# A change to a kernel

A Trainium2 kernel in Tile for eight cores. Each change is traced through the code before it is run; then its result is given, and at the end why.

## The inputs

From the reference program:

~~~python
kernel_name = 'mk_macaron_d1_jaxref_r8_b66e17'
~~~

The reference program's inputs, by name, type and shape, before any split over the cores:

~~~text
L0_attn_x: bfloat16 [4, 512, 128]
L0_attn_ln1_g: bfloat16 [128]
L0_attn_ln1_b: bfloat16 [128]
L0_attn_wq: bfloat16 [128, 128]
L0_attn_wk: bfloat16 [128, 128]
L0_attn_wv: bfloat16 [128, 128]
L0_attn_wo: bfloat16 [128, 128]
L0_attn_ln2_g: bfloat16 [128]
L0_attn_ln2_b: bfloat16 [128]
L0_attn_w1: bfloat16 [128, 512]
L0_attn_w2: bfloat16 [512, 128]
L0_ffn_router_W: bfloat16 [128, 8]
L0_ffn_router_b: bfloat16 [8]
L0_ffn_W1: bfloat16 [8, 128, 512]
L0_ffn_b1: bfloat16 [8, 512]
L0_ffn_W2: bfloat16 [8, 512, 128]
L0_ffn_b2: bfloat16 [8, 128]
~~~

## The kernel

This version passes the check below.

~~~python
from concourse import mybir, bass
from concourse.libnrt import PhysicalAddress, logical_to_physical_core_id, get_dma_mask_from_physical
BF = mybir.dt.bfloat16
F32 = mybir.dt.float32
U32 = mybir.dt.uint32
I8 = mybir.dt.int8
ALU = mybir.AluOpType
ACT = mybir.ActivationFunctionType
AX = mybir.AxisListType
POOL = mybir.EngineType.Pool
D, E, FF, H, T = 128, 8, 512, 16, 128
EPS = 1e-5
MAX_TRICK = (0, 2, 4, 6, 7)
def input_shard_spec():
    return {"L0_attn_x": ("core_a", ("core_b", "hbm"), None)}
def _phys(arm, rank):
    lg = arm.logical - arm.logical % 8 + rank
    return logical_to_physical_core_id(lg, arm.node_id_4, trn_type="TRN2")
def _transfer(src, dst, core, mask, sem):
    pa = PhysicalAddress.from_phys(core)
    return bass.RemoteDMATransfer(
        dma_engine_mask=mask, srcs=[src],
        dsts=[bass.Dst(dst, rid=pa.rid, pnc=pa.pnc, write_sem=sem.sem)])
def send_group(cc, arm, src, dst, ranks, sem, per):
    ps = _phys(arm, arm.logical % 8)
    taken, out = 0, []
    for r in ranks:
        pd = _phys(arm, r)
        free = get_dma_mask_from_physical(ps, pd) & ~taken
        mine = [e for e in range(16) if free >> e & 1][:per]
        assert len(mine) == per
        m = sum(1 << e for e in mine)
        taken |= m
        out.append(_transfer(src, dst, pd, m, sem))
    cc.remote_dma_fused(out)
def send_home(cc, arm, src, dst, sem):
    r = arm.logical % 8
    if r == 0:
        return
    ps, pd = _phys(arm, r), _phys(arm, 0)
    legal = [e for e in range(16) if get_dma_mask_from_physical(ps, pd) >> e & 1]
    m = sum(1 << legal[(2 * r + k) % len(legal)] for k in (0, 1))
    cc.remote_dma_fused([_transfer(src, dst, pd, m, sem),
                         _transfer(src, dst, ps, 0xFFFF & ~m, sem)])
def kernel(tc, ins, outs):
    nc = tc.nc
    x, out = ins["L0_attn_x"], outs[0]
    I = {k[3:]: v for k, v in ins.items()}
    with (
        tc.sbuf_pool(name="const", bufs=1) as cp,
        tc.sbuf_pool(name="work", bufs=2) as wp,
        tc.psum_pool(name="pz", bufs=2) as pz,
        tc.psum_pool(name="py", bufs=2) as py,
        tc.psum_pool(name="pm", bufs=4) as pm,
    ):
        xb = cp.tile([T, 2, D], BF, name="xb")
        w1 = cp.tile([D, E, FF], BF, name="w1")
        w2 = cp.tile([128, E, 4, D], BF, name="w2")
        w1d = I["ffn_W1"].rearrange("e d f -> d e f")
        w2d = I["ffn_W2"].rearrange("e (p c) d -> p e c d", c=4)
        nc.sync.dma_start(out=xb[:], in_=x.rearrange("b p d -> p b d"))
        rw = cp.tile([D, E], BF, name="rw")
        nc.gpsimd.dma_start(out=rw[:], in_=I["ffn_router_W"][:, :])
        rb = cp.tile([T, E], BF, name="rb")
        nc.gpsimd.dma_start(out=rb[:], in_=I["ffn_router_b"][None, :].broadcast_to([T, E]))
        b1n = cp.tile([E, FF], BF, name="b1n")
        nc.gpsimd.dma_start(out=b1n[:], in_=I["ffn_b1"][:, :])
        b2n = cp.tile([E, D], BF, name="b2n")
        nc.gpsimd.dma_start(out=b2n[:], in_=I["ffn_b2"][:, :])
        for k in range(0, E, 2):
            nc.sync.dma_start(out=w1[:, k:k + 2, :], in_=w1d[:, k:k + 2, :])
            eng = nc.scalar if k < 4 else nc.sync
            eng.dma_start(out=w2[:, k:k + 2], in_=w2d[:, k:k + 2])
        wqkv = cp.tile([D, 3, D], BF, name="wqkv")
        for i, n in enumerate(("wq", "wk", "wv")):
            nc.sync.dma_start(out=wqkv[:, i, :], in_=I["attn_" + n][:, :])
        lnp = cp.tile([4, D], BF, name="lnp")
        for i, n in enumerate(("ln1_g", "ln1_b", "ln2_g", "ln2_b")):
            nc.sync.dma_start(out=lnp[i:i + 1, :], in_=I["attn_" + n][None, :])
        wo = cp.tile([D, D], BF, name="wo")
        nc.sync.dma_start(out=wo[:], in_=I["attn_wo"][:, :])
        aw1 = cp.tile([D, FF], BF, name="aw1")
        nc.sync.dma_start(out=aw1[:], in_=I["attn_w1"][:, :])
        aw2 = cp.tile([128, 4, D], BF, name="aw2")
        nc.sync.dma_start(out=aw2[:], in_=I["attn_w2"].rearrange("(p c) d -> p c d", c=4))
        ident = cp.tile([128, 128], BF, name="ident")
        nc.gpsimd.memset(ident[:], 0.0)
        nc.gpsimd.affine_select(out=ident[:], in_=ident[:], compare_op=ALU.not_equal, fill=1.0,
                                base=0, pattern=[[-1, 128]], channel_multiplier=1)
        nhalf = cp.tile([128, 2], F32, name="nhalf")
        nc.vector.memset(nhalf[:], -0.5)
        iota8 = cp.tile([T, E], F32, name="iota8")
        nc.gpsimd.iota(iota8[:], pattern=[[1, E]], base=0, channel_multiplier=0,
                       allow_small_or_imprecise_dtypes=True)
        hm = cp.tile([128, H], F32, name="hm")
        nc.gpsimd.memset(hm[:], 1.0)
        nc.gpsimd.affine_select(out=hm[:], in_=hm[:], compare_op=ALU.is_ge, fill=0.0,
                                base=0, pattern=[[-8, H]], channel_multiplier=1)
        nc.gpsimd.affine_select(out=hm[:], in_=hm[:], compare_op=ALU.is_ge, fill=0.0,
                                base=7, pattern=[[8, H]], channel_multiplier=-1)
        mask = cp.tile([128, D + H], F32, name="mask")
        nc.vector.tensor_copy(out=mask[:, 0:D].rearrange("p (h e) -> p h e", e=8),
                              in_=hm[:].unsqueeze(2).broadcast_to([128, H, 8]))
        nc.vector.tensor_copy(out=mask[:, D:], in_=hm[:])
        b1t_ps = pm.tile([128, 4, E], BF, name="b1t_ps", tag="m")
        for c in range(4):
            nc.tensor.transpose(out=b1t_ps[:, c, :], in_=b1n[:, c::4], identity=ident[:E, :E])
        b1t = cp.tile([128, E, 4], F32, name="b1t")
        nc.vector.tensor_copy(out=b1t[:].rearrange("p e c -> p c e"), in_=b1t_ps[:])
        nb1 = cp.tile([128, E, 4], BF, name="nb1")
        nc.vector.tensor_scalar(out=nb1[:], in0=b1t[:], scalar1=-1.0, scalar2=None, op0=ALU.mult)
        b1pad = cp.tile([128, len(MAX_TRICK), 4, E], BF, name="b1pad")
        nc.gpsimd.memset(b1pad[:], 0.0)
        for i, e in enumerate(MAX_TRICK):
            nc.vector.tensor_copy(out=b1pad[:, i, :, e], in_=b1t[:, e, :])
        lnp_ps = pm.tile([128, 4], BF, name="lnp_ps", tag="m")
        nc.tensor.transpose(out=lnp_ps[:], in_=lnp[:], identity=ident[:4, :4])
        lnT = cp.tile([128, 4], F32, name="lnT")
        nc.vector.tensor_copy(out=lnT[:], in_=lnp_ps[:])
        b2e = cp.tile([E, D], BF, name="b2e")
        kvs = [cp.tile([128, D + H], BF, name=f"kvs{t}") for t in range(2)]
        kvr = [cp.tile([128, 4, D + H], BF, name=f"kvr{t}") for t in range(2)]
        yo = [cp.tile([T, D], BF, name=f"yo{t}") for t in range(2)]
        og = [cp.tile([T, 8, D], BF, name=f"og{t}") for t in range(2)]
        for t in range(2):
            nc.gpsimd.memset(kvr[t][:], 0.0)
            nc.gpsimd.memset(og[t][:], 0.0)
        def rstd_of(t, mv, n, name):
            c = wp.tile([T, 2], F32, name=f"rc_{name}{t}")
            nc.vector.tensor_scalar(out=c[:, 0:1], in0=mv[:, 1:2], scalar1=EPS, scalar2=None, op0=ALU.add)
            if n == 2:
                nc.vector.tensor_scalar(out=c[:, 1:2], in0=mv[:, 1:2], scalar1=1.0 + EPS,
                                        scalar2=EPS * EPS, op0=ALU.mult, op1=ALU.add)
            r = wp.tile([T, 2], F32, name=f"rs_{name}{t}")
            nc.gpsimd.tensor_tensor(out=r[:, 0:n], in0=c[:, 0:n], in1=nhalf[:, 0:n], op=ALU.pow)
            return r
        def stats(t, src, name):
            st = wp.tile([T, 6], F32, name=f"st_{name}{t}")
            nc.vector.bn_stats(out=st[:], in_=src)
            mv = wp.tile([T, 2], F32, name=f"mv_{name}{t}")
            nc.vector.bn_aggr(out=mv[:], in_=st[:])
            return mv
        def norm(t, src, mv, r, dt, name):
            o = wp.tile([T, D], dt, name=f"{name}{t}")
            nc.vector.tensor_scalar(out=o[:], in0=src, scalar1=mv[:, 0:1], scalar2=r,
                                    op0=ALU.subtract, op1=ALU.mult)
            return o
        def transposed(t, src, name):
            ps = pm.tile([128, 128], BF, name=f"tp_{name}{t}", tag="m")
            nc.tensor.transpose(out=ps[:], in_=src[:], identity=ident[:])
            return ps
        def ffn(t, src, which, first):
            mv = stats(t, src, f"f{which}")
            r = rstd_of(t, mv, 1, f"f{which}")
            xn = norm(t, src, mv, r[:, 0:1], BF, f"xn{which}")
            ps = transposed(t, xn, f"xn{which}")
            xT = wp.tile([D, T], BF, name=f"xT{which}{t}")
            nc.vector.tensor_copy(out=xT[:], in_=ps[:])
            lp = pm.tile([T, E], F32, name=f"lp{which}{t}", tag="m")
            nc.tensor.matmul(lp[:], lhsT=xT[:], rhs=rw[:], start=True, stop=True)
            lg = wp.tile([T, E], F32, name=f"lg{which}{t}")
            nc.vector.tensor_tensor(out=lg[:], in0=lp[:], in1=rb[:], op=ALU.add)
            mx = wp.tile([T, 8], F32, name=f"mx{which}{t}")
            nc.vector.max(out=mx[:], in_=lg[:])
            ix = wp.tile([T, 8], U32, name=f"ix{which}{t}")
            nc.vector.max_index(out=ix[:], in_max=mx[:], in_values=lg[:])
            ixf = wp.tile([T, 1], F32, name=f"ixf{which}{t}")
            nc.vector.tensor_copy(out=ixf[:], in_=ix[:, 0:1])
            nm = wp.tile([T, 1], F32, name=f"nm{which}{t}")
            nc.vector.tensor_scalar(out=nm[:], in0=mx[:, 0:1], scalar1=-1.0, scalar2=None, op0=ALU.mult)
            ex = wp.tile([T, E], F32, name=f"ex{which}{t}")
            sm = wp.tile([T, 1], F32, name=f"sm{which}{t}")
            nc.scalar.activation(ex[:], lg[:], ACT.Exp, bias=nm[:], accum_out=sm[:])
            pr = wp.tile([T, 1], F32, name=f"pr{which}{t}")
            nc.vector.reciprocal(out=pr[:], in_=sm[:])
            g = wp.tile([T, E], BF, name=f"g{which}{t}")
            g32 = wp.tile([T, E], F32, name=f"g32{which}{t}")
            nc.vector.tensor_scalar(out=g32[:], in0=iota8[:], scalar1=ixf[:], scalar2=pr[:],
                                    op0=ALU.is_equal, op1=ALU.mult)
            nc.vector.tensor_copy(out=g[:], in_=g32[:])
            gp = pm.tile([E, T], BF, name=f"gp{which}{t}", tag="m")
            nc.tensor.transpose(out=gp[:], in_=g[:], identity=ident[:])
            gT = wp.tile([E, T], BF, name=f"gT{which}{t}")
            nc.vector.tensor_copy(out=gT[:], in_=gp[:])
            acc = pm.tile([T, D], F32, name=f"acc{which}{t}", tag="m")
            if first:
                bp = pm.tile([E, D], F32, name="bp", tag="m")
                nc.tensor.matmul(bp[:], lhsT=ident[:E, :E], rhs=b2n[:], start=True, stop=False)
            for half in range(2):
                y = py.tile([T, 4, D], F32, name=f"y{which}{t}", tag="y")
                for k in range(4):
                    e = half * 4 + k
                    z = pz.tile([128, 4, T], F32, name=f"z{which}{t}", tag="z")
                    for c in range(4):
                        nc.tensor.matmul(z[:, c, :], lhsT=w1[:, e, c::4], rhs=xT[:], start=True, stop=True)
                    h = wp.tile([128, 4, T], BF, name=f"h{which}{t}", tag="h", bufs=3)
                    if e in MAX_TRICK:
                        nc.vector.tensor_tensor(out=h[:], in0=z[:],
                                                in1=nb1[:, e, :].unsqueeze(2).broadcast_to([128, 4, T]),
                                                op=ALU.max)
                    else:
                        for c in range(4):
                            nc.scalar.activation(h[:, c, :], z[:, c, :], ACT.Relu, bias=b1t[:, e, c:c + 1])
                    for c in range(4):
                        nc.tensor.matmul(y[:, k, :], lhsT=h[:, c, :], rhs=w2[:, e, c, :],
                                         start=c == 0, stop=c == 3)
                    if first and e in MAX_TRICK:
                        i = MAX_TRICK.index(e)
                        for c in range(4):
                            nc.tensor.matmul(bp[:], lhsT=b1pad[:, i, c, :], rhs=w2[:, e, c, :],
                                             start=False, stop=e == MAX_TRICK[-1] and c == 3)
                yg = wp.tile([T, 4, D], BF, name=f"yg{which}{t}", tag="yg")
                nc.vector.tensor_tensor(out=yg[:], in0=y[:],
                                        in1=g32[:, half * 4:half * 4 + 4].unsqueeze(2).broadcast_to([T, 4, D]),
                                        op=ALU.mult)
                for k in range(4):
                    nc.tensor.matmul(acc[:], lhsT=ident[:], rhs=yg[:, k, :],
                                     start=half == 0 and k == 0, stop=False)
            if first:
                nc.vector.tensor_copy(out=b2e[:], in_=bp[:])
            nc.tensor.matmul(acc[:], lhsT=gT[:], rhs=b2e[:], start=False, stop=True)
            return acc
        def residual_half(t, acc, base, dt, name, o=None):
            if o is None:
                o = wp.tile([T, D], dt, name=f"{name}{t}")
            nc.vector.scalar_tensor_tensor(out=o[:], in0=acc[:], scalar=0.5, in1=base,
                                           op0=ALU.mult, op1=ALU.add)
            return o
        def attention_kv(t, x1):
            mv = stats(t, x1[:], "a")
            r = rstd_of(t, mv, 2, "a")
            hn = norm(t, x1[:], mv, r[:, 1:2], BF, "hn")
            ps = transposed(t, hn, "hn")
            hT = wp.tile([D, T], BF, name=f"hT{t}")
            nc.vector.tensor_scalar(out=hT[:], in0=ps[:], scalar1=lnT[:, 0:1], scalar2=lnT[:, 1:2],
                                    op0=ALU.mult, op1=ALU.add)
            kv = pm.tile([T, 2, D], F32, name=f"kv{t}", tag="m")
            nc.tensor.matmul(kv[:].rearrange("p a b -> p (a b)"), lhsT=hT[:],
                             rhs=wqkv[:, 1:3, :].rearrange("p a b -> p (a b)"), start=True, stop=True)
            q = pm.tile([D, T], F32, name=f"q{t}", tag="m")
            nc.tensor.matmul(q[:], lhsT=wqkv[:, 0, :], rhs=hT[:], start=True, stop=True)
            def phi(src, name):
                ex = wp.tile([128, 128], F32, name=f"e{name}{t}")
                nc.scalar.activation(ex[:], src, ACT.Exp)
                rl = wp.tile([128, 128], F32, name=f"r{name}{t}")
                nc.vector.tensor_scalar(out=rl[:], in0=src, scalar1=0.0, scalar2=None, op0=ALU.max)
                o = wp.tile([128, 128], BF, name=f"p{name}{t}")
                nc.vector.scalar_tensor_tensor(out=o[:], in0=ex[:], scalar=1.0, in1=rl[:],
                                               op0=ALU.min, op1=ALU.add)
                return o
            pk = phi(kv[:, 0, :], "k")
            ve = wp.tile([T, D + H], BF, name=f"ve{t}")
            nc.gpsimd.memset(ve[:, D:], 1.0)
            nc.scalar.copy(ve[:, :D], kv[:, 1, :])
            kvp = pm.tile([128, D + H], F32, name=f"kvp{t}", tag="m")
            nc.tensor.matmul(kvp[:], lhsT=pk[:], rhs=ve[:], start=True, stop=True)
            nc.vector.tensor_tensor(out=kvs[t][:], in0=kvp[:], in1=mask[:], op=ALU.mult)
            pq = phi(q[:], "q")
            hf = norm(t, x1[:], mv, r[:, 0:1], F32, "hf")
            return pq, hf
        def attention_out(t, pq, hf, x1):
            nd = pm.tile([T, D + H], F32, name=f"nd{t}", tag="m")
            for s in range(4):
                nc.tensor.matmul(nd[:], lhsT=pq[:], rhs=kvr[t][:, s, :], start=s == 0, stop=s == 3)
            den = wp.tile([T, H], F32, name=f"den{t}")
            nc.vector.tensor_scalar(out=den[:], in0=nd[:, D:], scalar1=1e-6, scalar2=None, op0=ALU.add)
            rd = wp.tile([T, H], F32, name=f"rd{t}")
            nc.vector.reciprocal(out=rd[:], in_=den[:])
            at = wp.tile([T, D], BF, name=f"at{t}")
            nc.vector.tensor_tensor(out=at[:].rearrange("p (h e) -> p h e", e=8),
                                    in0=nd[:, :D].rearrange("p (h e) -> p h e", e=8),
                                    in1=rd[:].unsqueeze(2).broadcast_to([T, H, 8]), op=ALU.mult)
            ps = transposed(t, at, "at")
            aT = wp.tile([D, T], BF, name=f"aT{t}")
            nc.vector.tensor_copy(out=aT[:], in_=ps[:])
            wps = pm.tile([T, D], F32, name=f"wops{t}", tag="m")
            nc.tensor.matmul(wps[:], lhsT=aT[:], rhs=wo[:], start=True, stop=True)
            x2 = wp.tile([T, D], F32, name=f"x2{t}")
            nc.vector.tensor_tensor(out=x2[:], in0=wps[:], in1=hf[:], op=ALU.add)
            x12 = wp.tile([T, D], F32, name=f"x12{t}")
            nc.gpsimd.tensor_tensor(out=x12[:], in0=x2[:], in1=x1[:], op=ALU.add)
            mv = stats(t, x2[:], "b")
            r = rstd_of(t, mv, 1, "b")
            hn = norm(t, x2[:], mv, r[:, 0:1], BF, "mn")
            ps = transposed(t, hn, "mn")
            mT = wp.tile([D, T], BF, name=f"mT{t}")
            nc.vector.tensor_scalar(out=mT[:], in0=ps[:], scalar1=lnT[:, 2:3], scalar2=lnT[:, 3:4],
                                    op0=ALU.mult, op1=ALU.add)
            u = pz.tile([128, 4, T], F32, name=f"u{t}", tag="z")
            for c in range(4):
                nc.tensor.matmul(u[:, c, :], lhsT=aw1[:, c::4], rhs=mT[:], start=True, stop=True)
            qi = wp.tile([128, 4, T], I8, name=f"qi{t}")
            ga = wp.tile([128, 4, T], BF, name=f"ga{t}")
            mo = pm.tile([T, D], F32, name=f"mo{t}", tag="m")
            for c in (0, 2):
                nc.vector.tensor_scalar(out=qi[:, c:c + 2, :], in0=u[:, c:c + 2, :], scalar1=10.0, scalar2=None, op0=ALU.mult)
                nc.scalar.activation(ga[:, c:c + 2, :], qi[:, c:c + 2, :], ACT.Gelu_apprx_tanh, scale=0.1)
                for k in (c, c + 1):
                    nc.tensor.matmul(mo[:], lhsT=ga[:, k, :], rhs=aw2[:, k, :], start=k == 0, stop=k == 3)
            x3 = wp.tile([T, D], F32, name=f"x3{t}")
            nc.vector.tensor_tensor(out=x3[:], in0=mo[:], in1=x12[:], op=ALU.add)
            return x3
        with tc.collective(replica_groups=[list(range(8))],
                           shared_outs=[a[:] for a in (*kvr, *og)], sems=4) as cc:
            sems = cc.sems
            def exchange(t):
                for arm in tc.SwitchCoreId([POOL]):
                    r = arm.logical % 8
                    g = r // 4 * 4
                    send_group(cc, arm, kvs[t][:], kvr[t][:, r - g, :], range(g, g + 4), sems[t], 4)
                cc.wait_inc(sems[t], 16, acquire=[kvr[t][:]])
            def gather(t):
                for arm in tc.SwitchCoreId([POOL]):
                    send_home(cc, arm, yo[t][:], og[t][:, arm.logical % 8, :], sems[2 + t])
                cc.wait_inc(sems[2 + t], 14, acquire=[og[t][:]])
                ov = out.rearrange("(g t) (q p) d -> p g t q d", g=2, q=4)
                nc.sync.dma_start(out=ov[:, 0, t, 1:4], in_=og[t][:, 1:4])
                nc.scalar.dma_start(out=ov[:, 1, t], in_=og[t][:, 4:8])
                nc.sync.dma_start(out=ov[:, 0, t, 0:1], in_=yo[t][:].unsqueeze(1))
            x1, pq, hf = [0, 0], [0, 0], [0, 0]
            for t in range(2):
                acc = ffn(t, xb[:, t, :], 0, t == 0)
                x1[t] = residual_half(t, acc, xb[:, t, :], F32, "x1")
                pq[t], hf[t] = attention_kv(t, x1[t])
                exchange(t)
            for t in range(2):
                x3 = attention_out(t, pq[t], hf[t], x1[t])
                acc = ffn(t, x3[:], 1, False)
                residual_half(t, acc, x3[:], BF, "yo", yo[t])
                gather(t)
~~~

## The check

Each version is built for the chip and then run in the instruction-level simulator with its race detector on. The run must end, and the outputs must be finite and agree with the reference within bounds. A version can fail by a data race, a semaphore race, a deadlock, NaN or inf, wrong values, a read of memory that it has not written, or a refusal by the build. The simulator fills memory that was never written with NaN and refuses most reads of bytes that still belong to an earlier tile. Tile gives a tile its slot at its first write; tiles of one tag take their slots in the order in which the code first writes them, while other ready work may be reordered; a deadlock over slots is found when the kernel is built. The race detector takes semaphore waits and drains, with what follows from them, as order. Queue order serves between TensorE's matmuls and transposes, except in the row-tile case below; on another engine it does not order a compute instruction's write after an earlier compute instruction's read, whatever the distance. It also counts as data races, when nothing orders them, two engines on one PSUM bank and 32-partition quadrant, reads included; two matmuls from different row tiles of one tiling mode into one bank and quadrant; and two Pool instructions in which different Q7 cores both read or both write the same 16 partitions, the cores being counted from each operand's start partition. A wait on an engine's compute instruction covers its earlier compute instructions. Most reads of SBUF or PSUM bytes last written under another tensor's name are refused, padding included.

## Change 1, to the kernel above

~~~diff
--- before.py
+++ after.py
@@ -10,7 +10,10 @@
 POOL = mybir.EngineType.Pool
 D, E, FF, H, T = 128, 8, 512, 16, 128
 EPS = 1e-5
-MAX_TRICK = (0, 2, 4, 6, 7)
+LN2 = 0.6931471805599453
+PE = mybir.EngineType.PE
+MODE = "SADASADS"
+NDVE = [{"D": 4, "A": 0, "S": 2}[m] for m in MODE]
 def input_shard_spec():
     return {"L0_attn_x": ("core_a", ("core_b", "hbm"), None)}
 def _phys(arm, rank):
@@ -48,10 +51,10 @@
     I = {k[3:]: v for k, v in ins.items()}
     with (
         tc.sbuf_pool(name="const", bufs=1) as cp,
-        tc.sbuf_pool(name="work", bufs=2) as wp,
-        tc.psum_pool(name="pz", bufs=2) as pz,
+        tc.sbuf_pool(name="work", bufs=1) as wp,
+        tc.psum_pool(name="pz", bufs=4) as pz,
         tc.psum_pool(name="py", bufs=2) as py,
-        tc.psum_pool(name="pm", bufs=4) as pm,
+        tc.psum_pool(name="pm", bufs=8) as pm,
     ):
         xb = cp.tile([T, 2, D], BF, name="xb")
         w1 = cp.tile([D, E, FF], BF, name="w1")
@@ -59,18 +62,18 @@
         w1d = I["ffn_W1"].rearrange("e d f -> d e f")
         w2d = I["ffn_W2"].rearrange("e (p c) d -> p e c d", c=4)
         nc.sync.dma_start(out=xb[:], in_=x.rearrange("b p d -> p b d"))
+        b1n = cp.tile([E, FF], BF, name="b1n")
+        nc.scalar.dma_start(out=b1n[:], in_=I["ffn_b1"][:, :])
         rw = cp.tile([D, E], BF, name="rw")
-        nc.gpsimd.dma_start(out=rw[:], in_=I["ffn_router_W"][:, :])
-        rb = cp.tile([T, E], BF, name="rb")
-        nc.gpsimd.dma_start(out=rb[:], in_=I["ffn_router_b"][None, :].broadcast_to([T, E]))
-        b1n = cp.tile([E, FF], BF, name="b1n")
-        nc.gpsimd.dma_start(out=b1n[:], in_=I["ffn_b1"][:, :])
+        nc.scalar.dma_start(out=rw[:], in_=I["ffn_router_W"][:, :])
+        rb = cp.tile([1, E], BF, name="rb")
         b2n = cp.tile([E, D], BF, name="b2n")
-        nc.gpsimd.dma_start(out=b2n[:], in_=I["ffn_b2"][:, :])
         for k in range(0, E, 2):
             nc.sync.dma_start(out=w1[:, k:k + 2, :], in_=w1d[:, k:k + 2, :])
-            eng = nc.scalar if k < 4 else nc.sync
-            eng.dma_start(out=w2[:, k:k + 2], in_=w2d[:, k:k + 2])
+            if k == 0:
+                nc.scalar.dma_start(out=rb[:], in_=I["ffn_router_b"][None, :])
+            nc.sync.dma_start(out=w2[:, k:k + 2], in_=w2d[:, k:k + 2])
+        nc.sync.dma_start(out=b2n[:], in_=I["ffn_b2"][:, :])
         wqkv = cp.tile([D, 3, D], BF, name="wqkv")
         for i, n in enumerate(("wq", "wk", "wv")):
             nc.sync.dma_start(out=wqkv[:, i, :], in_=I["attn_" + n][:, :])
@@ -83,15 +86,68 @@
         nc.sync.dma_start(out=aw1[:], in_=I["attn_w1"][:, :])
         aw2 = cp.tile([128, 4, D], BF, name="aw2")
         nc.sync.dma_start(out=aw2[:], in_=I["attn_w2"].rearrange("(p c) d -> p c d", c=4))
+        junk = cp.tile([128, 512], BF, name="junk")
+        nc.vector.memset(junk[:], 0.0)
+        warm = py.tile([128, 512], F32, name="warm", tag="y")
+        for _ in range(9):
+            nc.tensor.matmul(warm[:], lhsT=junk[:, 0:128], rhs=junk[:], start=True, stop=True)
         ident = cp.tile([128, 128], BF, name="ident")
         nc.gpsimd.memset(ident[:], 0.0)
         nc.gpsimd.affine_select(out=ident[:], in_=ident[:], compare_op=ALU.not_equal, fill=1.0,
                                 base=0, pattern=[[-1, 128]], channel_multiplier=1)
-        nhalf = cp.tile([128, 2], F32, name="nhalf")
+        one = cp.tile([1, 512], BF, name="one")
+        nc.vector.memset(one[:], 1.0)
+        nhalf = cp.tile([128, 1], F32, name="nhalf")
         nc.vector.memset(nhalf[:], -0.5)
-        iota8 = cp.tile([T, E], F32, name="iota8")
-        nc.gpsimd.iota(iota8[:], pattern=[[1, E]], base=0, channel_multiplier=0,
-                       allow_small_or_imprecise_dtypes=True)
+        neg1 = cp.tile([128, 1], F32, name="neg1")
+        nc.vector.memset(neg1[:], -1.0)
+        iota8 = cp.tile([T, E], U32, name="iota8")
+        nc.gpsimd.iota(iota8[:], pattern=[[1, E]], base=0, channel_multiplier=0)
+        def rstd_of(t, var, eps, name):
+            r = wp.tile([T, 1], F32, name=f"rs_{name}{t}")
+            nc.gpsimd.scalar_tensor_tensor(out=r[:], in0=var, scalar=eps, in1=nhalf[:], op0=ALU.add, op1=ALU.pow)
+            return r
+        def stats(t, src, name):
+            st = wp.tile([T, 6], F32, name=f"st_{name}{t}")
+            nc.vector.bn_stats(out=st[:], in_=src)
+            mv = wp.tile([T, 2], F32, name=f"mv_{name}{t}")
+            nc.vector.bn_aggr(out=mv[:], in_=st[:])
+            return mv
+        def norm(t, src, mv, r, dt, name, eng=None):
+            o = wp.tile([T, D], dt, name=f"{name}{t}")
+            (eng or nc.vector).tensor_scalar(out=o[:], in0=src, scalar1=mv[:, 0:1], scalar2=r[:],
+                                             op0=ALU.subtract, op1=ALU.mult)
+            return o
+        def small(name, dt=F32, p=128, n=128):
+            return pm.tile([p, n], dt, name=name, tag="s", padded_shape=[128, 128 if dt == F32 else 256])
+        def transposed(t, src, name):
+            ps = small(f"tp_{name}{t}", BF)
+            nc.tensor.transpose(out=ps[:], in_=src[:], identity=ident[:])
+            return ps
+        def ffn_in(t, src, which):
+            mv = stats(t, src, f"f{which}")
+            r = rstd_of(t, mv[:, 1:2], EPS, f"f{which}")
+            xn = norm(t, src, mv, r, BF, f"xn{which}")
+            ps = transposed(t, xn, f"xn{which}")
+            xT = wp.tile([D, T], BF, name=f"xT{which}{t}")
+            nc.vector.tensor_copy(out=xT[:], in_=ps[:])
+            return xT
+        xT0 = [ffn_in(t, xb[:, t, :], 0) for t in range(2)]
+        b1t_ps = pm.tile([128, 4, E], BF, name="b1t_ps", tag="s", padded_shape=[128, 4, 64])
+        for c in range(4):
+            nc.tensor.transpose(out=b1t_ps[:, c, :], in_=b1n[:, c::4], identity=ident[:E, :E])
+        b1t = cp.tile([128, E, 4], F32, name="b1t")
+        nc.vector.tensor_copy(out=b1t[:].rearrange("p e c -> p c e"), in_=b1t_ps[:])
+        nb1 = cp.tile([128, E, 4], BF, name="nb1")
+        nc.vector.tensor_scalar(out=nb1[:], in0=b1t[:], scalar1=-1.0, scalar2=None, op0=ALU.mult)
+        eye8 = cp.tile([128, E, E], F32, name="eye8")
+        nc.gpsimd.memset(eye8[:], 0.0)
+        nc.gpsimd.affine_select(out=eye8[:], in_=eye8[:], compare_op=ALU.not_equal, fill=1.0,
+                                base=0, pattern=[[1, E], [-1, E]], channel_multiplier=0)
+        b1pad = cp.tile([128, E, 4, E], BF, name="b1pad")
+        for c in range(4):
+            nc.gpsimd.tensor_tensor(out=b1pad[:, :, c, :], in0=eye8[:],
+                                    in1=b1t[:, :, c].unsqueeze(2).broadcast_to([128, E, E]), op=ALU.mult)
         hm = cp.tile([128, H], F32, name="hm")
         nc.gpsimd.memset(hm[:], 1.0)
         nc.gpsimd.affine_select(out=hm[:], in_=hm[:], compare_op=ALU.is_ge, fill=0.0,
@@ -99,167 +155,120 @@
         nc.gpsimd.affine_select(out=hm[:], in_=hm[:], compare_op=ALU.is_ge, fill=0.0,
                                 base=7, pattern=[[8, H]], channel_multiplier=-1)
         mask = cp.tile([128, D + H], F32, name="mask")
-        nc.vector.tensor_copy(out=mask[:, 0:D].rearrange("p (h e) -> p h e", e=8),
+        nc.gpsimd.tensor_copy(out=mask[:, 0:D].rearrange("p (h e) -> p h e", e=8),
                               in_=hm[:].unsqueeze(2).broadcast_to([128, H, 8]))
-        nc.vector.tensor_copy(out=mask[:, D:], in_=hm[:])
-        b1t_ps = pm.tile([128, 4, E], BF, name="b1t_ps", tag="m")
-        for c in range(4):
-            nc.tensor.transpose(out=b1t_ps[:, c, :], in_=b1n[:, c::4], identity=ident[:E, :E])
-        b1t = cp.tile([128, E, 4], F32, name="b1t")
-        nc.vector.tensor_copy(out=b1t[:].rearrange("p e c -> p c e"), in_=b1t_ps[:])
-        nb1 = cp.tile([128, E, 4], BF, name="nb1")
-        nc.vector.tensor_scalar(out=nb1[:], in0=b1t[:], scalar1=-1.0, scalar2=None, op0=ALU.mult)
-        b1pad = cp.tile([128, len(MAX_TRICK), 4, E], BF, name="b1pad")
-        nc.gpsimd.memset(b1pad[:], 0.0)
-        for i, e in enumerate(MAX_TRICK):
-            nc.vector.tensor_copy(out=b1pad[:, i, :, e], in_=b1t[:, e, :])
-        lnp_ps = pm.tile([128, 4], BF, name="lnp_ps", tag="m")
-        nc.tensor.transpose(out=lnp_ps[:], in_=lnp[:], identity=ident[:4, :4])
+        nc.gpsimd.tensor_copy(out=mask[:, D:], in_=hm[:])
+        b2e = cp.tile([E, D], BF, name="b2e")
         lnT = cp.tile([128, 4], F32, name="lnT")
-        nc.vector.tensor_copy(out=lnT[:], in_=lnp_ps[:])
-        b2e = cp.tile([E, D], BF, name="b2e")
         kvs = [cp.tile([128, D + H], BF, name=f"kvs{t}") for t in range(2)]
         kvr = [cp.tile([128, 4, D + H], BF, name=f"kvr{t}") for t in range(2)]
         yo = [cp.tile([T, D], BF, name=f"yo{t}") for t in range(2)]
         og = [cp.tile([T, 8, D], BF, name=f"og{t}") for t in range(2)]
+        ve = [cp.tile([T, D + H], BF, name=f"ve{t}") for t in range(2)]
         for t in range(2):
             nc.gpsimd.memset(kvr[t][:], 0.0)
+            nc.gpsimd.memset(ve[t][:, D:], 1.0)
+        for t in range(2):
             nc.gpsimd.memset(og[t][:], 0.0)
-        def rstd_of(t, mv, n, name):
-            c = wp.tile([T, 2], F32, name=f"rc_{name}{t}")
-            nc.vector.tensor_scalar(out=c[:, 0:1], in0=mv[:, 1:2], scalar1=EPS, scalar2=None, op0=ALU.add)
-            if n == 2:
-                nc.vector.tensor_scalar(out=c[:, 1:2], in0=mv[:, 1:2], scalar1=1.0 + EPS,
-                                        scalar2=EPS * EPS, op0=ALU.mult, op1=ALU.add)
-            r = wp.tile([T, 2], F32, name=f"rs_{name}{t}")
-            nc.gpsimd.tensor_tensor(out=r[:, 0:n], in0=c[:, 0:n], in1=nhalf[:, 0:n], op=ALU.pow)
-            return r
-        def stats(t, src, name):
-            st = wp.tile([T, 6], F32, name=f"st_{name}{t}")
-            nc.vector.bn_stats(out=st[:], in_=src)
-            mv = wp.tile([T, 2], F32, name=f"mv_{name}{t}")
-            nc.vector.bn_aggr(out=mv[:], in_=st[:])
-            return mv
-        def norm(t, src, mv, r, dt, name):
-            o = wp.tile([T, D], dt, name=f"{name}{t}")
-            nc.vector.tensor_scalar(out=o[:], in0=src, scalar1=mv[:, 0:1], scalar2=r,
-                                    op0=ALU.subtract, op1=ALU.mult)
-            return o
-        def transposed(t, src, name):
-            ps = pm.tile([128, 128], BF, name=f"tp_{name}{t}", tag="m")
-            nc.tensor.transpose(out=ps[:], in_=src[:], identity=ident[:])
-            return ps
-        def ffn(t, src, which, first):
-            mv = stats(t, src, f"f{which}")
-            r = rstd_of(t, mv, 1, f"f{which}")
-            xn = norm(t, src, mv, r[:, 0:1], BF, f"xn{which}")
-            ps = transposed(t, xn, f"xn{which}")
-            xT = wp.tile([D, T], BF, name=f"xT{which}{t}")
-            nc.vector.tensor_copy(out=xT[:], in_=ps[:])
-            lp = pm.tile([T, E], F32, name=f"lp{which}{t}", tag="m")
-            nc.tensor.matmul(lp[:], lhsT=xT[:], rhs=rw[:], start=True, stop=True)
-            lg = wp.tile([T, E], F32, name=f"lg{which}{t}")
-            nc.vector.tensor_tensor(out=lg[:], in0=lp[:], in1=rb[:], op=ALU.add)
-            mx = wp.tile([T, 8], F32, name=f"mx{which}{t}")
-            nc.vector.max(out=mx[:], in_=lg[:])
-            ix = wp.tile([T, 8], U32, name=f"ix{which}{t}")
-            nc.vector.max_index(out=ix[:], in_max=mx[:], in_values=lg[:])
-            ixf = wp.tile([T, 1], F32, name=f"ixf{which}{t}")
-            nc.vector.tensor_copy(out=ixf[:], in_=ix[:, 0:1])
-            nm = wp.tile([T, 1], F32, name=f"nm{which}{t}")
-            nc.vector.tensor_scalar(out=nm[:], in0=mx[:, 0:1], scalar1=-1.0, scalar2=None, op0=ALU.mult)
-            ex = wp.tile([T, E], F32, name=f"ex{which}{t}")
-            sm = wp.tile([T, 1], F32, name=f"sm{which}{t}")
-            nc.scalar.activation(ex[:], lg[:], ACT.Exp, bias=nm[:], accum_out=sm[:])
-            pr = wp.tile([T, 1], F32, name=f"pr{which}{t}")
-            nc.vector.reciprocal(out=pr[:], in_=sm[:])
-            g = wp.tile([T, E], BF, name=f"g{which}{t}")
-            g32 = wp.tile([T, E], F32, name=f"g32{which}{t}")
-            nc.vector.tensor_scalar(out=g32[:], in0=iota8[:], scalar1=ixf[:], scalar2=pr[:],
-                                    op0=ALU.is_equal, op1=ALU.mult)
-            nc.vector.tensor_copy(out=g[:], in_=g32[:])
-            gp = pm.tile([E, T], BF, name=f"gp{which}{t}", tag="m")
-            nc.tensor.transpose(out=gp[:], in_=g[:], identity=ident[:])
-            gT = wp.tile([E, T], BF, name=f"gT{which}{t}")
-            nc.vector.tensor_copy(out=gT[:], in_=gp[:])
-            acc = pm.tile([T, D], F32, name=f"acc{which}{t}", tag="m")
+        def ffn(t, xT, which, first):
+            acc = small(f"acc{which}{t}")
             if first:
-                bp = pm.tile([E, D], F32, name="bp", tag="m")
+                bp = small("bp", p=E)
                 nc.tensor.matmul(bp[:], lhsT=ident[:E, :E], rhs=b2n[:], start=True, stop=False)
             for half in range(2):
-                y = py.tile([T, 4, D], F32, name=f"y{which}{t}", tag="y")
+                y = py.tile([T, 4, D], F32, name=f"y{which}{t}{half}", tag="y")
                 for k in range(4):
                     e = half * 4 + k
-                    z = pz.tile([128, 4, T], F32, name=f"z{which}{t}", tag="z")
+                    z = pz.tile([128, 4, T], F32, name=f"z{which}{t}{e}", tag="z")
                     for c in range(4):
                         nc.tensor.matmul(z[:, c, :], lhsT=w1[:, e, c::4], rhs=xT[:], start=True, stop=True)
-                    h = wp.tile([128, 4, T], BF, name=f"h{which}{t}", tag="h", bufs=3)
-                    if e in MAX_TRICK:
-                        nc.vector.tensor_tensor(out=h[:], in0=z[:],
-                                                in1=nb1[:, e, :].unsqueeze(2).broadcast_to([128, 4, T]),
+                    if e == 0:
+                        lp = small(f"lp{which}{t}", n=E)
+                        nc.tensor.matmul(lp[:], lhsT=xT[:], rhs=rw[:], start=True, stop=False)
+                        nc.tensor.matmul(lp[:], lhsT=one[:, 0:T], rhs=rb[:], start=False, stop=True)
+                        lg = wp.tile([T, E], F32, name=f"lg{which}{t}")
+                        nc.vector.tensor_copy(out=lg[:], in_=lp[:])
+                        mx = wp.tile([T, 8], F32, name=f"mx{which}{t}")
+                        nc.vector.max(out=mx[:], in_=lg[:])
+                        ix = wp.tile([T, 8], U32, name=f"ix{which}{t}")
+                        nc.vector.max_index(out=ix[:], in_max=mx[:], in_values=lg[:])
+                        oh = wp.tile([T, E], BF, name=f"oh{which}{t}")
+                        nc.vector.tensor_tensor(out=oh[:], in0=iota8[:], in1=ix[:, 0:1].broadcast_to([T, E]),
+                                                op=ALU.is_equal)
+                    h = wp.tile([128, 4, T], BF, name=f"h{which}{t}{e}", tag=f"h{t}", bufs=4)
+                    n = NDVE[e]
+                    if n:
+                        nc.vector.tensor_tensor(out=h[:, :n], in0=z[:, :n],
+                                                in1=nb1[:, e, :n].unsqueeze(2).broadcast_to([128, n, T]),
                                                 op=ALU.max)
-                    else:
-                        for c in range(4):
-                            nc.scalar.activation(h[:, c, :], z[:, c, :], ACT.Relu, bias=b1t[:, e, c:c + 1])
+                    for c in range(n, 4):
+                        nc.scalar.activation(h[:, c, :], z[:, c, :], ACT.Relu, bias=b1t[:, e, c:c + 1])
                     for c in range(4):
                         nc.tensor.matmul(y[:, k, :], lhsT=h[:, c, :], rhs=w2[:, e, c, :],
                                          start=c == 0, stop=c == 3)
-                    if first and e in MAX_TRICK:
-                        i = MAX_TRICK.index(e)
-                        for c in range(4):
-                            nc.tensor.matmul(bp[:], lhsT=b1pad[:, i, c, :], rhs=w2[:, e, c, :],
-                                             start=False, stop=e == MAX_TRICK[-1] and c == 3)
-                yg = wp.tile([T, 4, D], BF, name=f"yg{which}{t}", tag="yg")
+                    if first:
+                        for c in range(n):
+                            nc.tensor.matmul(bp[:], lhsT=b1pad[:, e, c, :], rhs=w2[:, e, c, :],
+                                             start=False, stop=e == E - 1 and c == n - 1)
+                yg = wp.tile([T, 4, D], BF, name=f"yg{which}{t}{half}", tag=f"yg{t}", bufs=2)
                 nc.vector.tensor_tensor(out=yg[:], in0=y[:],
-                                        in1=g32[:, half * 4:half * 4 + 4].unsqueeze(2).broadcast_to([T, 4, D]),
+                                        in1=oh[:, half * 4:half * 4 + 4].unsqueeze(2).broadcast_to([T, 4, D]),
                                         op=ALU.mult)
+                if half == 0:
+                    nm = wp.tile([T, 1], F32, name=f"nm{which}{t}")
+                    nc.gpsimd.tensor_scalar(out=nm[:], in0=mx[:, 0:1], scalar1=-1.0, scalar2=LN2,
+                                            op0=ALU.mult, op1=ALU.add)
+                    ex = wp.tile([T, E], F32, name=f"ex{which}{t}")
+                    sm = wp.tile([T, 1], F32, name=f"sm{which}{t}")
+                    nc.scalar.activation(ex[:], lg[:], ACT.Exp, bias=nm[:], accum_out=sm[:])
+                    pr = wp.tile([T, 1], F32, name=f"pr{which}{t}")
+                    nc.vector.reciprocal(out=pr[:], in_=sm[:])
+                    gp = small(f"gp{which}{t}", BF, p=E)
+                    nc.tensor.transpose(out=gp[:], in_=oh[:], identity=ident[:])
+                    gT = wp.tile([E, T], BF, name=f"gT{which}{t}")
+                    nc.vector.tensor_copy(out=gT[:], in_=gp[:])
                 for k in range(4):
                     nc.tensor.matmul(acc[:], lhsT=ident[:], rhs=yg[:, k, :],
                                      start=half == 0 and k == 0, stop=False)
             if first:
                 nc.vector.tensor_copy(out=b2e[:], in_=bp[:])
             nc.tensor.matmul(acc[:], lhsT=gT[:], rhs=b2e[:], start=False, stop=True)
-            return acc
-        def residual_half(t, acc, base, dt, name, o=None):
-            if o is None:
-                o = wp.tile([T, D], dt, name=f"{name}{t}")
-            nc.vector.scalar_tensor_tensor(out=o[:], in0=acc[:], scalar=0.5, in1=base,
+            return acc, pr
+        def residual(t, acc, pr, base, o):
+            nc.vector.scalar_tensor_tensor(out=o[:], in0=acc[:], scalar=pr[:], in1=base,
                                            op0=ALU.mult, op1=ALU.add)
-            return o
         def attention_kv(t, x1):
             mv = stats(t, x1[:], "a")
-            r = rstd_of(t, mv, 2, "a")
-            hn = norm(t, x1[:], mv, r[:, 1:2], BF, "hn")
+            r2 = rstd_of(t, mv[:, 1:2], EPS * EPS / (1.0 + EPS), "a2")
+            hn = norm(t, x1[:], mv, r2, BF, "hn")
             ps = transposed(t, hn, "hn")
             hT = wp.tile([D, T], BF, name=f"hT{t}")
             nc.vector.tensor_scalar(out=hT[:], in0=ps[:], scalar1=lnT[:, 0:1], scalar2=lnT[:, 1:2],
                                     op0=ALU.mult, op1=ALU.add)
-            kv = pm.tile([T, 2, D], F32, name=f"kv{t}", tag="m")
-            nc.tensor.matmul(kv[:].rearrange("p a b -> p (a b)"), lhsT=hT[:],
-                             rhs=wqkv[:, 1:3, :].rearrange("p a b -> p (a b)"), start=True, stop=True)
-            q = pm.tile([D, T], F32, name=f"q{t}", tag="m")
-            nc.tensor.matmul(q[:], lhsT=wqkv[:, 0, :], rhs=hT[:], start=True, stop=True)
+            kv = pz.tile([T, 4, D], F32, name=f"kv{t}", tag="z")
+            nc.tensor.matmul(kv[:, 0, :], lhsT=one[:, 0:128], rhs=one[:, 0:128], start=True, stop=False)
+            nc.tensor.matmul(kv[:, 0, :], lhsT=hT[:], rhs=wqkv[:, 1, :], start=False, stop=True)
+            nc.tensor.matmul(kv[:, 1, :], lhsT=hT[:], rhs=wqkv[:, 2, :], start=True, stop=True)
+            nc.tensor.matmul(kv[:, 2, :], lhsT=one[:, 0:128], rhs=one[:, 0:128], start=True, stop=False)
+            nc.tensor.matmul(kv[:, 2, :], lhsT=wqkv[:, 0, :], rhs=hT[:], start=False, stop=True)
             def phi(src, name):
                 ex = wp.tile([128, 128], F32, name=f"e{name}{t}")
-                nc.scalar.activation(ex[:], src, ACT.Exp)
-                rl = wp.tile([128, 128], F32, name=f"r{name}{t}")
-                nc.vector.tensor_scalar(out=rl[:], in0=src, scalar1=0.0, scalar2=None, op0=ALU.max)
+                nc.scalar.activation(ex[:], src, ACT.Exp, bias=neg1[:])
                 o = wp.tile([128, 128], BF, name=f"p{name}{t}")
-                nc.vector.scalar_tensor_tensor(out=o[:], in0=ex[:], scalar=1.0, in1=rl[:],
-                                               op0=ALU.min, op1=ALU.add)
+                nc.vector.scalar_tensor_tensor(out=o[:], in0=ex[:], scalar=1.0, in1=src,
+                                               op0=ALU.min, op1=ALU.max)
                 return o
             pk = phi(kv[:, 0, :], "k")
-            ve = wp.tile([T, D + H], BF, name=f"ve{t}")
-            nc.gpsimd.memset(ve[:, D:], 1.0)
-            nc.scalar.copy(ve[:, :D], kv[:, 1, :])
-            kvp = pm.tile([128, D + H], F32, name=f"kvp{t}", tag="m")
-            nc.tensor.matmul(kvp[:], lhsT=pk[:], rhs=ve[:], start=True, stop=True)
+            nc.scalar.copy(ve[t][:, :D], kv[:, 1, :])
+            kvp = py.tile([128, D + H], F32, name=f"kvp{t}", tag="y", padded_shape=[128, 512])
+            nc.tensor.matmul(kvp[:], lhsT=pk[:], rhs=ve[t][:], start=True, stop=True)
             nc.vector.tensor_tensor(out=kvs[t][:], in0=kvp[:], in1=mask[:], op=ALU.mult)
-            pq = phi(q[:], "q")
-            hf = norm(t, x1[:], mv, r[:, 0:1], F32, "hf")
+            pq = phi(kv[:, 2, :], "q")
+            r = rstd_of(t, mv[:, 1:2], EPS, "a1")
+            hf = norm(t, x1[:], mv, r, F32, "hf", nc.gpsimd)
             return pq, hf
         def attention_out(t, pq, hf, x1):
-            nd = pm.tile([T, D + H], F32, name=f"nd{t}", tag="m")
+            nd = py.tile([T, D + H], F32, name=f"nd{t}", tag="y", padded_shape=[128, 512])
             for s in range(4):
                 nc.tensor.matmul(nd[:], lhsT=pq[:], rhs=kvr[t][:, s, :], start=s == 0, stop=s == 3)
             den = wp.tile([T, H], F32, name=f"den{t}")
@@ -273,15 +282,15 @@
             ps = transposed(t, at, "at")
             aT = wp.tile([D, T], BF, name=f"aT{t}")
             nc.vector.tensor_copy(out=aT[:], in_=ps[:])
-            wps = pm.tile([T, D], F32, name=f"wops{t}", tag="m")
+            wps = small(f"wops{t}")
             nc.tensor.matmul(wps[:], lhsT=aT[:], rhs=wo[:], start=True, stop=True)
             x2 = wp.tile([T, D], F32, name=f"x2{t}")
             nc.vector.tensor_tensor(out=x2[:], in0=wps[:], in1=hf[:], op=ALU.add)
+            mv = stats(t, x2[:], "b")
+            r = rstd_of(t, mv[:, 1:2], EPS, "b")
             x12 = wp.tile([T, D], F32, name=f"x12{t}")
             nc.gpsimd.tensor_tensor(out=x12[:], in0=x2[:], in1=x1[:], op=ALU.add)
-            mv = stats(t, x2[:], "b")
-            r = rstd_of(t, mv, 1, "b")
-            hn = norm(t, x2[:], mv, r[:, 0:1], BF, "mn")
+            hn = norm(t, x2[:], mv, r, BF, "mn")
             ps = transposed(t, hn, "mn")
             mT = wp.tile([D, T], BF, name=f"mT{t}")
             nc.vector.tensor_scalar(out=mT[:], in0=ps[:], scalar1=lnT[:, 2:3], scalar2=lnT[:, 3:4],
@@ -291,7 +300,7 @@
                 nc.tensor.matmul(u[:, c, :], lhsT=aw1[:, c::4], rhs=mT[:], start=True, stop=True)
             qi = wp.tile([128, 4, T], I8, name=f"qi{t}")
             ga = wp.tile([128, 4, T], BF, name=f"ga{t}")
-            mo = pm.tile([T, D], F32, name=f"mo{t}", tag="m")
+            mo = small(f"mo{t}")
             for c in (0, 2):
                 nc.vector.tensor_scalar(out=qi[:, c:c + 2, :], in0=u[:, c:c + 2, :], scalar1=10.0, scalar2=None, op0=ALU.mult)
                 nc.scalar.activation(ga[:, c:c + 2, :], qi[:, c:c + 2, :], ACT.Gelu_apprx_tanh, scale=0.1)
@@ -317,14 +326,21 @@
                 nc.sync.dma_start(out=ov[:, 0, t, 1:4], in_=og[t][:, 1:4])
                 nc.scalar.dma_start(out=ov[:, 1, t], in_=og[t][:, 4:8])
                 nc.sync.dma_start(out=ov[:, 0, t, 0:1], in_=yo[t][:].unsqueeze(1))
-            x1, pq, hf = [0, 0], [0, 0], [0, 0]
+            x1 = [wp.tile([T, D], F32, name=f"x1{t}") for t in range(2)]
+            pq, hf = [0, 0], [0, 0]
             for t in range(2):
-                acc = ffn(t, xb[:, t, :], 0, t == 0)
-                x1[t] = residual_half(t, acc, xb[:, t, :], F32, "x1")
+                acc, pr = ffn(t, xT0[t], 0, t == 0)
+                if t == 0:
+                    lnp_ps = small("lnp_ps", BF, n=4)
+                    nc.tensor.transpose(out=lnp_ps[:], in_=lnp[:], identity=ident[:4, :4])
+                    nc.vector.tensor_copy(out=lnT[:], in_=lnp_ps[:])
+                    nc.vector.tensor_scalar(out=lnT[:, 0:1], in0=lnT[:, 0:1], scalar1=(1.0 + EPS) ** -0.5,
+                                            scalar2=None, op0=ALU.mult)
+                residual(t, acc, pr, xb[:, t, :], x1[t])
                 pq[t], hf[t] = attention_kv(t, x1[t])
                 exchange(t)
             for t in range(2):
                 x3 = attention_out(t, pq[t], hf[t], x1[t])
-                acc = ffn(t, x3[:], 1, False)
-                residual_half(t, acc, x3[:], BF, "yo", yo[t])
+                acc, pr = ffn(t, ffn_in(t, x3[:], 1), 1, False)
+                residual(t, acc, pr, x3[:], yo[t])
                 gather(t)
~~~

### Trace

1. The diff in order:
   - Constants: `MAX_TRICK` goes; `LN2`, `PE`, `MODE`, `NDVE` come.
   - Pools: `work` 2→1 buffer, `pz` 2→4, `pm` 4→8; tag "m" becomes "s" with `padded_shape` of 512 bytes.
   - Loads: `rw`, `b1n` move to the scalar queue, `b2n` to sync; `rb` becomes [1, E].
   - New constants and tiles: `junk`, `warm`, `one`, `neg1`, `eye8`, U32 `iota8`; `ve` becomes persistent.
   - `ffn`: split by `ffn_in`; one-hot `oh`; the 0.5 and softmax scale move to `residual`.
   - Attention: `kv` and q share one z tile; `phi` folds its +1 into PSUM; `kvp` and `nd` use tag "y".
   - Driver: `lnT` is filled after the first `ffn`; `x1` is made up front. Semaphores are unchanged.

2. `work` at bufs=1. Could a reused slot block? The names carry `t` and `which`, for example `f"rs_{name}{t}"`, with "a1" and "a2" separated. Shared tags `h{t}` and `yg{t}` keep explicit buffers of 4 and 2. Each h is consumed by its y matmuls before the fifth first write needs its slot. No cycle appears.

3. Routing. For e=0, `lp` gets `xT·rw`, then K=1 `one·rb` with start=False, giving logits plus bias. `oh` compares U32 iota with `ix[:, 0:1]`, both integers, into bf16 0/1. `nm = -max + LN2` doubles the exponential sum, so `pr` is half the top probability. `residual` multiplies `acc` by it. This equals the old 0.5·g32 form.

4. Bias trick. `NDVE` is 2,0,4,0,2,0,4,2. For e=0, chunks 0 and 1 use max(z, -b1) and 2, 3 use Relu plus bias. `b1pad[:, e, c, :]` is `eye8` times b1, so only column e is non-zero, and `bp` adds `w2`·b1 for exactly c < n. At e=2 that is four chunks; at e=7 two, with stop at c=1. The sums agree.

5. `phi`. `kv[:, 0, :]` and `kv[:, 2, :]` start with ones·ones and K=1, so they hold x+1. Exp with bias -1 gives exp(x); min with 1 and max with x+1 gives elu+1. The groups in this bank are opened and closed one after another in code. Each finished group's data survives a later start, which clears bits only. The values close.

6. Double norm. The old factor is rsqrt(var(1+EPS)+EPS²). The new one is rsqrt(var+EPS²/(1+EPS)), with `lnT[:, 0:1]` scaled by (1+EPS)^-0.5. They are equal. `lnT` is written after its transpose and before `hT` reads it, with tracked dependencies.

7. Engines and memories. Pool operands are SBUF: `mv`, `nhalf`, `x1`, `mx`, `b1t`. Vector instructions have at most one PSUM tensor: `phi` reads ex from SBUF and src from PSUM. `ve[:, D:]` is memset before its matmul. `kvr` and `og` memsets remain before the shared-memory exchange. `warm` is written and never read.

8. PSUM room. `pz` takes 4 banks and `py` 2. Eight "s" tiles of 128·4 = 512 bytes are 4096 bytes, two banks, making exactly eight if `padded_shape` sets the slot. If each slot were padded to a full bank the total would be 14. The explicit sub-bank `padded_shape` and the exact sum of eight favour packing four tiles to a bank; the allocator's line is not printed.

9. Question: which open accumulation shares a bank with another tag-s write? The Trainium skill (PSUM) states that a first_mm matmul clears written-bits for the whole 2 KiB bank in the quadrants it writes, and that a 2-byte PE transpose clears them likewise. An open group then overwrites at its next matmul.

10. `bp` and early "s" writes. The order is tp00, tp01, b1t, bp, lp, gp, acc, lnp: slots 0 to 7 in rotation. `bp` is slot 3, first bank. lp, gp, acc are slots 4 to 6, second bank. Under that rotation lp and gp leave `bp` alone, and gp precedes `acc` opening. lnp, slot 7, shares acc00's bank. Its transpose has no dependency on acc and may move between halves when its loads are in. That hazard is only possible.

11. Second trip. Continuing the numbering: tp_hn0 is 8, lp01 9, gp01 10, acc01 11, tp_hn1 12, tp_at0 13, wops0 14, tp_mn0 15, mo0 16, tp_xn10 17, lp10 18, gp10 19, acc10 20, tp_at1 21, wops1 22, tp_mn1 23. For acc01 the next "s" tile is tp_hn1, which needs acc01's result, so nothing intrudes there.

12. Under that rotation acc10 is slot 4 and tp_at1, wops1, tp_mn1 are slots 5 to 7: one bank. acc10 opens with `start=half == 0 and k == 0` after half 0, and continues after half 1 with start False. `attention_out(1, ...)` depends on `kvr[1]`, `pq[1]`, `hf[1]`, all issued before this ffn, and not on acc10. `nd1` follows y10's second half in first-write order, and a y slot is free once y of half 0 has been read. So nd1, den, rd and at can run during experts 4 to 7, when Vector has room (expert 5 is all Activation).

13. tp_at1 then needs only that acc10 was first written, which holds. Placed before acc10's half-1 matmuls, it clears acc10's bits in all four quadrants. The next `acc[:]` matmul overwrites instead of adding, and tokens routed to experts 0 to 3 lose their term. No data dependency joins acc10 and `at1`. TensorE order cannot help, since the order itself does the harm. A different slot policy with lowest-free slots would also tend to put them in one bank.

14. Bank conflicts. Two engines on different "s" tiles in one bank would race unless Tile tracks banks across slots. It serializes same-bank pairs within a tensor; whether slots count as one tensor is not printed.

15. Semaphores: `wait_inc` of 16 and 14 and the senders are unchanged. No deadlock was found in tags z or y, since kv, kvp, nd and u come in dependency order.

16. Weighing: the arithmetic holds. The strongest fault is the shared bank under a long-open `acc`, met when attention for t=1 overlaps the second `ffn` for t=0; it depends on packing and schedule. A space refusal is the alternative if slots are padded to banks. The forecast is finite but wrong values, with considerable doubt.

Verdict before the run: it gives wrong values (chance of passing: 43 in 100).

### Result

The version was refused by the build.

~~~text
ValueError: I-174: Engine Pool is invalid for TensorScalarPtr instruction. Must be DVE. A scalar_tensor_tensor runs only on the Vector engine (DVE), and the compiler refuses the program. Use nc.vector.scalar_tensor_tensor
~~~

## Trying a fix

The message refuses a `scalar_tensor_tensor` on Pool, named there TensorScalarPtr, and requires DVE. Change 1 rewrote `rstd_of` with one `nc.gpsimd.scalar_tensor_tensor`, adding `eps` and raising to `nhalf`. It is the only such call on Pool; those in `phi` and `residual` use `nc.vector`. The first call comes from `ffn_in`, while `xT0` is made. A repair must supply (var + eps)^-0.5 without that form. Pool can keep both steps: a `tensor_scalar` with the immediate `eps`, then the `tensor_tensor` with `ALU.pow` that the passing kernel used. Both helper operands are one column wide, matching the new `nhalf`. The Pool `tensor_scalar` in `norm` for `hf` takes column scalars; the message's third sentence restricts only `scalar_tensor_tensor`, so that line likely stands and stays unchanged.

~~~diff
--- before.py
+++ after.py
@@ -106,5 +106,7 @@
         def rstd_of(t, var, eps, name):
             r = wp.tile([T, 1], F32, name=f"rs_{name}{t}")
-            nc.gpsimd.scalar_tensor_tensor(out=r[:], in0=var, scalar=eps, in1=nhalf[:], op0=ALU.add, op1=ALU.pow)
+            c = wp.tile([T, 1], F32, name=f"rc_{name}{t}")
+            nc.gpsimd.tensor_scalar(out=c[:], in0=var, scalar1=eps, scalar2=None, op0=ALU.add)
+            nc.gpsimd.tensor_tensor(out=r[:], in0=c[:], in1=nhalf[:], op=ALU.pow)
             return r
         def stats(t, src, name):
~~~

The refused form is gone, and the two replacement instructions compute the same value with a tracked dependency through `c`. Each `c` has its own name and needs four bytes per partition, so no slot is shared. The hidden risks are larger: the Pool `norm` for `hf`, the packing of eight tag "s" tiles into two PSUM banks, and an open `acc` whose written-bits a neighbour may clear. These leave the outcome near even. Chance of passing: 54 in 100.

The patched version was refused by the build.

~~~text
ValueError: Not enough space for pool "pm" with 16 kb per partition, max_allocated=0 in MemoryType.PSUM. There was 2 banks left
Pool allocated at kernel.py:57
~~~

### A second try, on top of the first

The first fault is gone: the Pool refusal no longer appears, and an allocation fault that it hid now shows. The new message says that pool "pm" needs 16 kb per partition while 2 banks are left. Change 1 set its tag "s" to eight slots; 16 kb over eight is one 2 KiB bank each, so the 512-byte `padded_shape` does not pack four tiles to a bank. `pz` takes four banks and `py` two: 4 + 2 + 8 is 14 against 8. A repair has to make the pools total at most eight. Two slots for "s" keep the deeper `pz`. In code order at most two "s" tiles are live: `bp` with `lp`, then with `gp`, then with `acc`; `lnp_ps` follows the copy of `bp` into `b2e`.

~~~diff
--- before.py
+++ after.py
@@ -55,5 +55,5 @@
         tc.psum_pool(name="pz", bufs=4) as pz,
         tc.psum_pool(name="py", bufs=2) as py,
-        tc.psum_pool(name="pm", bufs=8) as pm,
+        tc.psum_pool(name="pm", bufs=2) as pm,
     ):
         xb = cp.tile([T, 2, D], BF, name="xb")
~~~

The banks become 4 + 2 + 2 = 8, and no two live tiles share a bank, so a transpose cannot clear the written-bits of an open `acc` or `bp`. The new risk is a slot deadlock, but every "s" tile can be released in code order with two slots. If slots rotate, `gp` waits for `bp`, whose matmuls need neither `gp` nor `acc`. Numerics and the Pool `norm` remain unproven by a run. Chance of passing: 77 in 100.

The patched version passed the check.

The run confirms that the split `rstd_of`, the Pool `norm` for `hf` and the pools at eight banks pass together; the patched version was not run on a chip. The two patches together cure both refusals. The second gives up six of the eight tag "s" slots and leaves two, against the four of `pm` in the first kernel. No run tested `bufs=2` alone. The `padded_shape` of the "s" tiles buys no room.

## Why change 1 failed

The first rule comes from the build's message: a `scalar_tensor_tensor` runs only on the Vector engine. Before the change, `nc.vector.tensor_scalar` added EPS and `nc.gpsimd.tensor_tensor` took the power, and each `scalar_tensor_tensor` line was on `nc.vector`. That protected them.

The second run adds a rule on space: a slot of a PSUM pool takes at least one whole bank here, and a smaller `padded_shape` does not make tiles share it. The Trainium skill (PSUM) gives eight banks of 2 KiB per partition. In the first kernel the pools had 2, 2 and 4 slots, eight banks in all, which protected it. The change raised `pz` and `pm` together and counted on four small tiles to a bank.

The build stops at the Pool instruction before it reports the space, so the first fault hid the second.

On a chip. The build refuses this version, so no program exists and nothing reaches a chip.

The trace in hindsight. Step 7 went wrong. It lists "Pool operands are SBUF: `mv`, `nhalf`, ..." and so checks memory only, taking for granted that Pool accepts the opcode. Step 6 reads the new `rstd_of` for its algebra alone. Every earlier `scalar_tensor_tensor` used `nc.vector`, which made the moved opcode a clear thing to question, though only the builder's rule settles it.

Step 8 computed both totals, eight and 14, and then favoured packing because the sum came out exact; the second run shows 14. Step 16 kept the space refusal as the alternative, and that was the second fault. Steps 9 to 13 forecast a clear of an open `acc` through a shared bank. That needs two live "s" tiles in one bank, which the allocator does not give, so the forecast of wrong values falls with the packing. The slot numbers in steps 10 to 12 also assume eight slots packed four to a bank. The patched version keeps the change's order of `acc` matmuls and passes. The algebra of steps 3 to 6 holds.

To carry over. When a change fuses two instructions into a `scalar_tensor_tensor` on `nc.gpsimd`, check the opcode against the engine as well as the operands' memory: the builder accepts it on Vector only. When it raises PSUM `bufs`, count at least one whole bank per slot, whatever a smaller `padded_shape` says, and compare the sum over the pools with eight.
